# A change to a kernel

A Trainium2 kernel in raw Bass. Each change is traced through the code before it is run; then its result is given, and at the end why.

## The inputs

From the reference program:

~~~python
kernel_name = 'mk_cond_seq_d1_seqx_r4_e9ce3f'
~~~

The reference program's inputs, by name, type and shape:

~~~text
x: float32 [2, 1024, 288]
cond_1152: float32 [2, 288]
L0_cond_w_adaln: float32 [288, 1728]
L0_cond_b_adaln: float32 [1728]
L0_cond_w_qkv: float32 [288, 864]
L0_cond_b_qkv: float32 [864]
L0_cond_w_proj: float32 [288, 288]
L0_cond_b_proj: float32 [288]
L0_cond_w_gate: float32 [288, 4]
L0_cond_w1: float32 [4, 288, 1152]
L0_cond_b1: float32 [4, 1152]
L0_cond_w2: float32 [4, 1152, 288]
L0_cond_b2: float32 [4, 288]
~~~

## The kernel

This version passes the check below. Parts that the changes do not touch are left out, as marked.

~~~python
import math
from contextlib import ExitStack
import concourse.bass as bass
from concourse import mybir
ALU = mybir.AluOpType
ACT = mybir.ActivationFunctionType
AX = mybir.AxisListType
F32 = mybir.dt.float32
F32R = mybir.dt.float32r
F16 = mybir.dt.float16
I32 = mybir.dt.int32
U32 = mybir.dt.uint32
P = 128
B, N, C = 2, 1024, 288
T = B * N
NT = T // P
NH, HD = 16, 18
# ... lines 18 to 20 left out
NG = NH // GH
GG = B * NG
GC = GH * HD
HALF = N // 2
KT = N // P
# ... lines 26 to 53 left out
def split_weights(eng, hi, lo, raw, done):
# ... lines 55 to 58 left out
    for i, q in enumerate((1, 3)):
        s = slice(q * HP, q * HP + REM)
# ... lines 61 to 68 left out
def rounds(*stages, extra=None):
    for r in range(min(0, *(d for d, _ in stages)), NT + max(d for d, _ in stages)):
# ... lines 71 to 75 left out
def build_kernel(nc, x, cond, w_adaln, b_adaln, w_qkv, b_qkv, w_proj, b_proj, w_gate, w1, b1, w2, b2, out):
    outer = ExitStack()
    def sb(stack, name, shape, dt=F32):
        return stack.enter_context(nc.sbuf_tensor(name, shape, dt))
    def far(stack, name, shape, dt=F32):
        return stack.enter_context(nc.sbuf_tensor(name, shape, dt, side="right"))
    def pb(stack, name, shape, dt=F32):
        return stack.enter_context(nc.psum_tensor(name, shape, dt))
    def sem(stack, name):
        return stack.enter_context(nc.semaphore(name))
# ... lines 86 to 126 left out
class OutputTiles:
    BUFS = 4
    def __init__(self, sb, sem, stack, o_dram):
        self.o_dram = o_dram
        self.tiles = sb(stack, "o_in", [P, self.BUFS, 3 * P])
        self.stored = [sem(stack, f"out_st{i}") for i in range(2)]
        self.loaded = [sem(stack, f"o_ld{i}") for i in range(self.BUFS)]
    def load(self, sp, t):
        b, half, qt = t // KT, (t % KT) // QT, t % QT
# ... lines 136 to 143 left out
class LateWeights:
# ... lines 145 to 167 left out
    def projection_weights(self, far, stack, heads):
        words = far(stack, "wp", [P, B * 5 * C], F32R)
# ... lines 170 to 173 left out
        self.wg = far(stack, "wg", [P, 3, HP])
        self.bp_raw = far(stack, "bp_raw", [2 * HP, C])
        self.bp = far(stack, "bp", [2 * HP, B, C], F32R)
        self.ones = far(stack, "ones", [2 * HP, P], F32R)
# ... lines 178 to 203 left out
    def store_expert_biases(self, eng):
        eng.wait_ge(self.tail_ld, 48)
        eng.wait_ge(self.eb_ok, 2)
        for e in range(NE):
            s = slice(e * HT, (e + 1) * HT)
# ... lines 209 to 213 left out
    def load_tail_chunk(self, eng, i):
        c = slice(i * C, (i + 1) * C)
# ... lines 216 to 226 left out
    def store_tail_chunk(self, eng, i):
        c = slice(i * C, (i + 1) * C)
# ... lines 229 to 262 left out
    def load_piece(self, eng, e, i):
# ... lines 264 to 267 left out
        if i < 3:
            c = slice(i * self.PIECE, (i + 1) * self.PIECE)
# ... lines 270 to 274 left out
        else:
            r = slice((i - 3) * self.PIECE, (i - 2) * self.PIECE)
            eng.dma_start(buf[:, :, 0:C], self.w2[e, r].rearrange("(k p) n -> p k n", p=P))\
               .then_inc(self.piece_ld[i % 2], 16)
    def piece(self, e, i):
        (w1s, w2s), raw = self.places[e], self.raw(e, i)
        if i < 3:
            c = slice(i * self.PIECE, (i + 1) * self.PIECE)
            hi, lo = (w[:, :, c] for w in w1s)
        else:
            r = slice(3 * (i - 3), 3 * (i - 2))
# ... lines 286 to 290 left out
    def piece_high(self, act, e, i):
        raw, hi, _ = self.piece(e, i)
# ... lines 293 to 299 left out
    def split_piece(self, pool, e, i):
        raw, hi, _ = self.piece(e, i)
# ... lines 302 to 310 left out
def split_set(eng, wqk, raw, i, steps=range(4), done=0):
    wqk_hi, wqk_lo, _, w_ld, w_split, _ = wqk
# ... lines 313 to 315 left out
    for step in steps:
# ... lines 317 to 321 left out
        else:
            q = (1, 3)[step - 2]
            r = slice(q * HP, q * HP + REM)
# ... lines 325 to 327 left out
class HeadParts:
    Q_LO, Q_HI, K_HI, K_LO = range(4)
    BLOCK = 64
    MAX_ROW = 3 * HD
    STACKS = 3
    def __init__(self, nc, sb, sem, stack, x_hi, x_lo, wqk):
        self.nc, self.x, self.wqk = nc, (x_hi, x_lo), wqk
        self.parts = [sb(stack, f"parts{i}", [P, 4, 2, HALF], F32R) for i in range(2)]
        self.wqk_raw = f32(self.parts[1][:].rearrange("p a b n -> p (a b n)"))[:, 0:6 * C]\
            .rearrange("p (k a n) -> p k a n", k=3, a=2)
        self.stacks = [sb(stack, f"stack{i}", [P, 2, 2, 2, HALF], F32R) for i in range(2)]
        self.proj_f = sb(stack, "proj_f", [P, HALF])
        self.proj_mm = sem(stack, "proj_mm")
        self.proj_ok = sem(stack, "proj_ok")
        self.parts_ok = sem(stack, "parts_ok")
        self.ones_ok = sem(stack, "stack_ones_ok")
        self.stack_ld = [sem(stack, f"stack_ld{h}") for h in range(GH)]
# ... lines 345 to 354 left out
    def ones_rows(self, pool, i):
        for hh in range(2):
            s = slice(hh * self.BLOCK + HP, (hh + 1) * self.BLOCK)
            pool.memset(f32(self.stacks[i][s, :, 1]), 1.0).then_inc(self.ones_ok, 1)
            pool.wait_ge(self.ones_ok, 2 * i + hh + 1)
    def products(self, n, bank, some=slice(0, len(PRODUCTS))):
        _, half, at, width, _, _ = self.unit(n)
        nc, tok = self.nc, (n // len(BATCH_UNITS)) * N + half * HALF
        for i, (xs, xk, ws, wk) in list(enumerate(PRODUCTS))[some]:
            mm = nc.tensor.matmul(bank[0:width], self.wqk[ws][:, wk, at:at + width], self.x[xs][:, xk, tok:tok + HALF],
                                  start=(i == 0), stop=(i == 6))
        return mm
    def multiply(self, n, bank):
        self.products(n, bank[:]).then_inc(self.proj_mm, 1)
    def bias(self, n):
        kind, _, _, width, _, _ = self.unit(n)
        return self.wqk[2][0:width, kind:kind + 1]
    def high(self, act, n, bank):
        _, _, _, width, hi, _ = self.unit(n)
        act.wait_ge(self.proj_mm, n + 1)
        self.nc.scalar.activation(hi, bank[0:width], ACT.Identity, bias=self.bias(n))
    def whole(self, act, n, bank):
# ... lines 377 to 379 left out
        self.nc.scalar.activation(self.proj_f[0:width], bank[0:width], ACT.Identity, bias=self.bias(n))\
            .then_inc(self.proj_ok, 1)
    def low(self, pool, n):
        _, _, _, width, hi, lo = self.unit(n)
        pool.wait_ge(self.proj_ok, n + 1)
        pool.tensor_tensor(lo, self.proj_f[0:width], f32(hi), ALU.subtract).then_inc(self.parts_ok, 1)
    def load_stack(self, eng, g, some=range(GH)):
# ... lines 387 to 389 left out
        for h in some:
# ... lines 391 to 393 left out
            for q, (first, second) in enumerate(kinds):
                row = (h % 2) * self.BLOCK + q * HD
                dst = f32(self.stacks[g % self.STACKS][row:row + HD, h // 2])
                if head < 14:
                    r = slice(head % 7 * HD, head % 7 * HD + HD)
# ... lines 399 to 401 left out
                else:
                    for a, high in enumerate((first == self.Q_HI, second == self.K_HI)):
                        r = slice((2 * a + head - 14) * HD, (2 * a + head - 13) * HD)
# ... lines 405 to 407 left out
def setup(nc, sb, pb, sem, xt, cond, w_adaln, b_adaln, w_qkv, b_qkv, x_hi, x_lo, mod_late, g_mlp, ident, half_neg, v_aug,
# ... lines 409 to 412 left out
    with ctx:
# ... lines 414 to 466 left out
        def _(sp):
            for b in range(B):
                sp.dma_start(cond_t[:, :, b], cond[b].rearrange("(k p) -> p k", p=KC)).then_inc(cond_ld, 16)
            for part, cols in enumerate((slice(0, EARLY), slice(EARLY, MOD))):
# ... lines 471 to 485 left out
        def _(pool):
# ... lines 487 to 494 left out
            def roots(b):
                s = slice(b * KT, (b + 1) * KT)
# ... lines 497 to 499 left out
            def add_shift(t):
# ... lines 501 to 503 left out
                nc.gpsimd.tensor_tensor(h[:, t % 4, 0:C], x_in[:, t], mod_early[:, t // KT, SH_MSA:SH_MSA + C],
# ... lines 505 to 521 left out
        def _(act):
# ... lines 523 to 527 left out
            def normalise(t):
                act.wait_ge(shift_ok, 2 * (t // KT) + 2)
# ... lines 530 to 548 left out
        def _(dve):
# ... lines 550 to 567 left out
            def variances(b):
                s = slice(b * KT, (b + 1) * KT)
                dve.wait_ge(mv_ok, (b + 1) * KT)
                nc.vector.tensor_scalar(veps[:, s], mv[:, s, 1], LN_EPS, None, ALU.add).then_inc(veps_ok, 1)
            def shifts(b):
                s = slice(b * KT, (b + 1) * KT)
# ... lines 574 to 584 left out
            for t in range(KT):
                tile_stats(t)
            for t in range(KT):
# ... lines 588 to 594 left out
            def scale(t):
                dve.wait_ge(xn_ok, t + 1)
                nc.vector.tensor_tensor(x_in[:, t], x_in[:, t], mod_early[:, t // KT, SC_MSA:SC_MSA + C],
                                        ALU.mult).then_inc(xm_ok, 1)
            def low_parts(t):
                s = slice(t * P, (t + 1) * P)
# ... lines 601 to 608 left out
            def beside(r):
                if 2 * B + r < len(MOD_BLOCKS):
                    modulation(2 * B + r)
                for i in (2 * r, 2 * r + 1):
                    if i < KT:
                        tile_stats(KT + i)
                    if 0 <= i - 2 < KT:
                        tile_moments(KT + i - 2)
# ... lines 617 to 622 left out
        def _(pe):
            def modulation(i):
# ... lines 625 to 629 left out
                for k in range(KN):
                    rows = slice(0, KC + (k == KN - 1))
# ... lines 632 to 668 left out
            for _ in range(8):
                nc.tensor.matmul(mod_ps[0][0:7 * HD], wqk_hi[:, 0, 0:7 * HD], x_hi[:, 0, 0:HALF], start=True, stop=True)
STEPS = 2 * KT
# ... lines 672 to 678 left out
def score_item(g, st, h):
    before = sum(GH * STEPS + len(UNITS_IN.get(i, ())) for i in range(g))
    return LEAD_UNITS + before + GH * st + h + sum(st > at for at in UNITS_IN.get(g, ()))
def proj_item(n):
    if n < SETUP_UNITS + LEAD_UNITS:
        return n - SETUP_UNITS
    return next(score_item(g, st, GH - 1) + 1 for g in UNITS_IN for st in UNITS_IN[g] if UNITS_IN[g][st] == n)
class MaxPlan:
    def __init__(self):
        self.lead, self.steps, self.last = [], [[] for _ in range(STEPS * GG)], []
        self.rows_at, self.out_at, self.count, self.block = {}, {}, 0, 0
# ... lines 690 to 693 left out
        for t, items in enumerate(self.steps):
            g, st = t // STEPS, t % STEPS
# ... lines 696 to 699 left out
            if st == KT + 2:
                self.turn(items, "out", 2 * g)
            if st == 2 and g >= 1:
# ... lines 703 to 705 left out
        self.turn(self.last, "out", 2 * GG - 1)
        tail = next(t for t in reversed(range(len(self.steps))) if any(it[1] == "max" for it in self.steps[t])) + 1
        self.tail = score_item(tail // STEPS, tail % STEPS, 0)
        self.last_max = max(it[0] for items in self.steps for it in items if it[1] == "max")
    def maxima(self, items, upto):
        while self.block < min(upto, 2 * GG * BLOCKS):
# ... lines 712 to 714 left out
            items.append((self.count, "max", self.block // BLOCKS, self.block % BLOCKS, n))
            self.block, self.count = self.block + n, self.count + 1
    def turn(self, items, kind, turn):
        (self.rows_at if kind == "rows" else self.out_at)[turn] = self.count
        items.append((self.count, kind, turn, 0, 0))
        self.count += 1
def attention(nc, sb, pb, sem, w_qkv, ident, v_aug, wqk, heads, o_dram, late, outputs_in, mod_late):
    ctx = ExitStack()
    with ctx:
        w_split, parts_ok, stack_ld = wqk[4], heads.parts_ok, heads.stack_ld
        heads.stacks.append(sb(ctx, "stack2", [P, 2, 2, 2, HALF], F32R))
        stack = heads.stacks
# ... lines 727 to 736 left out
        m_ps = [pb(ctx, f"m_ps{i}", [P, 2, HALF]) for i in range(2)]
# ... lines 738 to 740 left out
        max_free = sem(ctx, "max_free")
        rowmax_ok = sem(ctx, "rowmax_ok")
        rows_step = sem(ctx, "rows_step")
        rows_ld = [[sem(ctx, f"rows_ld{i}_{j}") for j in range(PAIRS)] for i in range(2)]
# ... lines 745 to 750 left out
        plan = MaxPlan()
        def max_bank(n):
            return m_ps[n % 2][:, 0]
        def score_bank(k):
            spare = [m_ps[i][:, 1] for i in range(2)]
            first = [s_ps[(plan.tail + i) % S_BANKS][:] for i in range(S_BANKS)]
            return s_ps[k % S_BANKS][:] if k < plan.tail else (first + spare)[(k - plan.tail) % TAIL_BANKS]
        block = ctx.enter_context(nc.Block())
        @block.sync
        def _(sp):
# ... lines 761 to 764 left out
            def load_rows_of_max(g, half):
                sp.wait_ge(max_free, 2 + plan.rows_at[2 * g + half] + 1)
                for j in range(PAIRS):
                    for part, rows in enumerate((rows_hi, rows_lo)):
                        for hh in range(2):
                            row = hh * heads.BLOCK + heads.MAX_ROW + part
                            r = slice((hh * PAIRS + j) * QT, (hh * PAIRS + j + 1) * QT)
                            sp.dma_start(f32(stack[g % heads.STACKS][row:row + 1, j, 0, half])
# ... lines 773 to 775 left out
            def store(g, half):
                sp.wait_ge(max_free, 2 + plan.out_at[2 * g + half] + 1)
# ... lines 778 to 782 left out
            for g in range(GG):
# ... lines 784 to 794 left out
                if g == GG - 2:
                    for h in range(GH):
                        sp.wait_ge(stack_ld[h], heads.stack_count(GG - 1, h))
# ... lines 798 to 800 left out
                if g == GG - 1:
# ... lines 802 to 804 left out
                if g + 1 < GG:
                    load_rows_of_max(g + 1, 0)
                if g + 2 < GG:
                    load_stack(g + 2)
                if g == GG - 2:
                    for i in (2, 3):
                        late.load_piece(sp, 0, i)
            for half in range(2):
                sp.wait_ge(out_st[half], 16 * (GG - 1))
            for t in range(outputs_in.BUFS):
                outputs_in.load(sp, t)
            store(GG - 1, 1)
        @block.gpsimd
        def _(pool):
            def parts(n):
                _, _, _, width, hi, lo = heads.unit(n)
# ... lines 821 to 833 left out
            for g in range(GG - 2):
# ... lines 835 to 847 left out
        def _(act):
# ... lines 849 to 855 left out
            def exponential(g, st, h):
                k = score_item(g, st, h)
                act.wait_ge(slot_mm, k + 1)
                if h == 0:
                    act.wait_ge(pv_free, 16 * g + st + 1)
                nc.scalar.activation(probs[:, st % 2, h], score_bank(k), ACT.Exp, scale=SCALE)\
                  .then_inc(slot_free, 1)
            def out_of_bank(turn):
                act.wait_ge(pv_free, 2 + KT * (turn + 1))
                if turn >= 1:
                    act.wait_ge(max_mm, plan.out_at[turn - 1] + 1)
# ... lines 867 to 870 left out
            for g in range(GG):
                for st in range(STEPS):
                    for h in range(GH):
                        exponential(g, st, h)
                    if st == 0 and g >= 1:
                        out_of_bank(2 * g - 1)
                    if st == KT:
                        out_of_bank(2 * g)
                    if st in UNITS_IN.get(g, {}):
                        project(UNITS_IN[g][st])
            out_of_bank(2 * GG - 1)
        @block.vector
        def _(dve):
            nc.vector.memset(o_ps[:], 0.0).then_inc(zero_ok, 1)
            dve.sem_inc(max_free, 2)
            def maxima(n, turn, first, count):
                half = turn % 2
                dve.wait_ge(max_mm, n + 1)
                nc.vector.tensor_reduce(negmax[:, half, first:first + count], m_ps[n % 2][:], AX.X, ALU.max, negate=True)\
                  .then_inc(max_free, 1)
                if first + count == BLOCKS:
                    dve.wait_ge(max_free, 2 + n + 1)
# ... lines 893 to 895 left out
            def rows(n, turn):
                g, half = turn // 2, turn % 2
                bank = max_bank(n)
# ... lines 899 to 902 left out
                nc.vector.tensor_copy(rows_hi[:], bank[0:GH * QT, 0:P]).then_inc(rows_step, 1)
                dve.wait_ge(rows_step, turn + 1)
                nc.vector.tensor_tensor(rows_lo[:], bank[0:GH * QT, 0:P], f32(rows_hi[:]),
                                        ALU.subtract).then_inc(max_free, 1)
            def normalise(n, turn):
# ... lines 908 to 914 left out
                nc.vector.tensor_tensor(o_norm[:], o[:, :, 0:HD],
                                        rsum[:, half].unsqueeze(2).broadcast_to([P, QT * GH, HD]),
                                        ALU.mult).then_inc(max_free, 1)
            def item(n, kind, turn, first, count):
                if kind == "max":
                    maxima(n, turn, first, count)
                elif kind == "rows":
                    rows(n, turn)
                else:
                    normalise(n, turn)
            for items in (plan.lead, *plan.steps, plan.last):
                for it in items:
                    item(*it)
        @block.tensor
        def _(pe):
            pe.sem_inc(pv_free, 2)
            def project(n, some):
                k = proj_item(n)
                if some.start == 0:
                    pe.wait_ge(w_split, 12)
                    pe.wait_ge(slot_free, k + 1)
                mm = heads.products(n, s_ps[k % S_BANKS][:], some)
                if some.stop == len(PRODUCTS):
                    mm.then_inc(slot_mm, 1)
            def maxima(n, turn, first, count):
                g, half = turn // 2, turn % 2
                s = g % heads.STACKS
                pe.wait_ge(max_free, n + 1)
                for i in range(count):
                    if half == 0 and (first + i) % (BLOCKS // PAIRS) == 0:
                        for hh in range(2):
                            head = 2 * ((first + i) // (BLOCKS // PAIRS)) + hh
                            pe.wait_ge(stack_ld[head], heads.stack_count(g, head))
                    hh, kh, qt, j = ((first + i) % 2, (first + i) // 2 % 2, (first + i) // 4 % QT,
                                     (first + i) // (4 * QT))
                    r = slice(hh * heads.BLOCK, hh * heads.BLOCK + heads.MAX_ROW)
                    mm = nc.tensor.matmul(m_ps[n % 2][:, i], stack[s][r, j, 0, half, qt * P:(qt + 1) * P], stack[s][r, j, 1, kh],
                                          start=True, stop=True)
                mm.then_inc(max_mm, 1)
            def rows(n, turn):
                pe.wait_ge(max_free, n + 1)
                pe.wait_ge(rowmax_ok, turn + 1)
                nc.tensor.transpose(max_bank(n)[0:GH * QT, 0:P], rowmax[:, turn % 2], ident[:]).then_inc(max_mm, 1)
            def outputs(n, turn):
                pe.wait_ge(max_free, n + 1)
                pe.wait_ge(o_evac, turn + 1)
                for t in range(QT):
                    mm = nc.tensor.transpose(max_bank(n)[:, t * P:(t + 1) * P], o_sb[:, t * P:(t + 1) * P],
                                             ident[:])
                mm.then_inc(max_mm, 1)
            def item(n, kind, turn, first, count):
                if kind == "max":
                    maxima(n, turn, first, count)
                elif kind == "rows":
                    rows(n, turn)
                else:
                    outputs(n, turn)
            def scores(g, st, j):
                half, kt, s = st // KT, st % KT, g % heads.STACKS
                if kt == 0:
                    pe.wait_ge(rows_ld[half][j], 64 * (g + 1))
                for hh in range(2):
                    k = score_item(g, st, 2 * j + hh)
                    if k < plan.tail + S_BANKS:
                        pe.wait_ge(slot_free, k + 1)
                    else:
                        pe.wait_ge(slot_free, k + 1 - (TAIL_BANKS - S_BANKS))
                        pe.wait_ge(max_free, 2 + plan.last_max + 1)
                    r = slice(hh * heads.BLOCK, hh * heads.BLOCK + heads.MAX_ROW + 2)
                    nc.tensor.matmul(score_bank(k), stack[s][r, j, 1, kt // QT, (kt % QT) * P:(kt % QT + 1) * P],
                                     stack[s][r, j, 0, half], start=True, stop=True).then_inc(slot_mm, 1)
            def values(g, st):
                half, kt = st // KT, st % KT
                pe.wait_ge(slot_free, S_BANKS + score_item(g, st, GH - 1) + 1)
                if kt == 0:
                    n = 2 * g + half
                    if n == 0:
                        pe.wait_ge(zero_ok, 1)
                    else:
                        pe.wait_ge(o_evac, n)
                tile = (g // NG) * KT + kt
                for h in range(GH):
                    mm = nc.tensor.matmul(o_ps[h * HP:h * HP + HA], v_aug[:, tile, (g % NG) * GH + h],
                                          probs[:, st % 2, h], start=(kt == 0), stop=(kt == KT - 1))
                mm.then_inc(pv_free, 1)
            def busy(bank, count):
# ... lines 1001 to 1006 stand in the diff
                        r = slice(hh * heads.BLOCK, hh * heads.BLOCK + heads.MAX_ROW)
                        nc.tensor.matmul(s_ps[hh][:], stack[0][r, 0, 0, 0, 0:P], stack[0][r, 0, 1, 0], start=True, stop=True)
            busy(0, 8)
            for i, it in enumerate(plan.lead):
                item(*it)
                if i >= 4 + 2 * LEAD_UNITS:
                    if i == 4 + 2 * LEAD_UNITS:
                        pe.wait_ge(slot_free, S_BANKS + 2)
                    busy(1, 2)
                if 3 <= i < 3 + 2 * LEAD_UNITS:
                    unit, second = divmod(i - 3, 2)
                    project(SETUP_UNITS + unit, slice(4, len(PRODUCTS)) if second else slice(0, 4))
            for g in range(GG):
                for st in range(STEPS):
                    items = plan.steps[STEPS * g + st]
                    tail = score_item(g, st, 0) >= plan.tail
                    scores(g, st, 0)
                    if tail:
                        scores(g, st, 1)
                    for it in items[:1]:
                        item(*it)
                    if st >= 1:
# ... lines 1029 to 1034 stand in the diff
                        item(*it)
                    unit = UNITS_IN.get(g, {}).get(st)
                    if unit is not None:
                        project(unit, slice(0, 4))
                    for it in items[2:]:
                        item(*it)
                    if unit is not None:
                        project(unit, slice(4, len(PRODUCTS)))
            values(GG - 1, STEPS - 1)
            busy_at_end(3)
            for it in plan.last:
                item(*it)
            busy_at_end(6)
def between(nc, sb, pb, sem, xt, ot, outputs_in, mod_late, ident, half_neg, xn_dram, gate_bank, logits, late, x1_st):
    ctx = ExitStack()
    DEEP = X1_BUFS
    QUAD = P // HP
    PIECES_FROM = 11
    with ctx:
        o_in = outputs_in.tiles
        sb(ctx, "place1", [P, EXPERT_WORDS], F32R)
        late.w_raw = sb(ctx, "w_raw1", [P, 2, 3, late.PIECE])
        x_t = sb(ctx, "x2_t", [P, 2, QUAD, 3, P])
        gate_t = sb(ctx, "gate_t", [P, 2, P])
        x_in = sb(ctx, "xr", [P, DEEP, C])
        ot_hi = sb(ctx, "ot_hi", [P, 3, 3, P], F32R)
        ot_lo = sb(ctx, "ot_lo", [P, 3, 2, P], F32R)
        x1 = sb(ctx, "x1", [P, DEEP, C])
        stats = sb(ctx, "stats2", [P, 2, 6])
        mv = sb(ctx, "mv2", [P, 4, 2])
        veps = sb(ctx, "veps2", [P, NT])
        rstd = sb(ctx, "rstd2", [P, NT])
        xc = sb(ctx, "xc", [P, 3, C])
        xs = sb(ctx, "xs", [P, 3, C])
        h = sb(ctx, "h2", [P, 4, 3 * P])
        to_ps = [pb(ctx, f"to_ps{i}", [P, 3, P]) for i in range(3)]
        y_ps = [pb(ctx, f"y_ps{i}", [P, 512]) for i in range(2)]
        tx_ps = [pb(ctx, f"tx_ps{i}", [P, 3, P]) for i in range(2)]
        quad_ps, back_ps = gate_bank[:, 0:P], gate_bank[:, P:2 * P]
        xr_ld = [sem(ctx, f"xr_ld{i}") for i in range(DEEP)]
        xn_st = [sem(ctx, f"xn_st{i}") for i in range(4)]
        h_one = sem(ctx, "h_one")
        orem_ok = sem(ctx, "orem_ok")
        to_mm = sem(ctx, "to_mm")
        ohi_ok = sem(ctx, "ohi_ok")
        olo_ok = sem(ctx, "olo_ok")
        y_mm = sem(ctx, "y_mm")
        x1_ok = sem(ctx, "x1_ok")
        stat_ok = sem(ctx, "stat_ok2")
        mv_ok = sem(ctx, "mv_ok2")
        veps_ok = sem(ctx, "veps_ok2")
        rstd_ok = sem(ctx, "rstd_ok2")
        xc_ok = sem(ctx, "xc_ok")
        xs_ok = sem(ctx, "xs_ok")
        h_ok = sem(ctx, "h_ok2")
        rem_ok = sem(ctx, "rem_ok2")
        tx_mm = sem(ctx, "tx_mm")
        xt_ok = sem(ctx, "xt_ok2")
        quad_mm = sem(ctx, "quad_mm")
        quad_ok = sem(ctx, "quad_ok")
        block = ctx.enter_context(nc.Block())
        @block.sync
        def _(sp):
            def load(t):
                if t >= 4:
                    sp.wait_ge(to_mm, t - 3)
                    if t == KT:
                        for half in range(2):
                            sp.wait_ge(outputs_in.stored[half], 16 * GG)
                    outputs_in.load(sp, t)
            def load_x(t):
                if t >= DEEP:
                    sp.wait_ge(x1_ok, t - DEEP + 1)
                sp.dma_start(x_in[:, t % DEEP], xt[:, t]).then_inc(xr_ld[t % DEEP], 16)
            def store(t):
                sp.wait_ge(x1_ok, t + 1)
                sp.dma_start(ot[:, t], x1[:, t % DEEP]).then_inc(x1_st[t % DEEP], 16)
            def store_row(t):
                sp.wait_ge(rem_ok, t + 1)
                sp.dma_start(xn_dram[:, t], h[:, t % 4]).then_inc(xn_st[t % 4], 16)
            def piece(r):
# ... lines 1116 to 1124 left out
        def _(pool):
# ... lines 1126 to 1131 left out
            def add_shift(t):
# ... lines 1133 to 1136 left out
                nc.gpsimd.tensor_tensor(h[:, t % 4, 0:C], xs[:, t % 3], mod_late[:, t // KT, SH_MLP:SH_MLP + C],
# ... lines 1138 to 1144 left out
        def _(act):
# ... lines 1146 to 1179 left out
        def _(dve):
# ... lines 1181 to 1199 left out
            def variance_and_centre(t):
# ... lines 1201 to 1205 left out
                nc.vector.scalar_tensor_tensor(out=xc[:, t % 3], in0=x1[:, t % DEEP], scalar=mv[:, t % 4, 0:1],
                                               in1=mod_late[:, t // KT, SC_MLP:SC_MLP + C],
# ... lines 1208 to 1221 left out
        def _(pe):
# ... lines 1223 to 1229 left out
            def project(t):
# ... lines 1231 to 1236 left out
                nc.tensor.matmul(y_ps[t % 2][:, 0:C], late.ones[:], late.bp[:, t // KT], start=True, stop=False)
                for i, (xs, xk, ws, wk) in enumerate(PRODUCTS):
                    mm = nc.tensor.matmul(y_ps[t % 2][:, 0:C], (ot_hi, ot_lo)[xs][:, t % 3, xk],
                                          (late.wp_hi, late.wp_lo)[ws][t // KT][:, wk],
# ... lines 1241 to 1271 left out
def mixture(nc, sb, pb, sem, out, xn_dram, g_mlp, ident, gate_bank, logits, late, weights, add_st):
# ... lines 1273 to 1280 left out
    with ctx:
# ... lines 1282 to 1295 left out
        with routing:
# ... lines 1297 to 1316 left out
            count = routing_buffer("r_count", [NE])
# ... lines 1318 to 1344 left out
            hot_b = routing_buffer("r_hot_b", [2, KT, P], F16)
# ... lines 1346 to 1402 left out
        def _(sp):
# ... lines 1404 to 1410 left out
        def _(pool):
# ... lines 1412 to 1476 left out
        def _(act):
# ... lines 1478 to 1515 left out
        def _(dve):
# ... lines 1517 to 1520 left out
            for i in range(NE):
                for js, beat in ((slice(0, i), ALU.is_gt), (slice(i + 1, NE), ALU.is_ge)):
# ... lines 1523 to 1537 left out
            nc.vector.tensor_reduce(count[:], chosen[:], AX.X, ALU.add).then_inc(count_ok, 1)
# ... lines 1539 to 1614 left out
            by_row = [P, KT, P]
            for i in range(2 * NE):
                if i >= 2:
                    dve.wait_ge(table_mm, i - 1)
                rows = row_of[:, i // 2, (i % 2) * KT:(i % 2 + 1) * KT]
# ... lines 1620 to 1638 left out
            nc.vector.tensor_scalar(ids_b[:], idx[:], KT, None, ALU.bitwise_and).then_inc(ids_ok, 1)
# ... lines 1640 to 1648 left out
            def x_low(j):
                rem = slice(2 * HP, BIAS_AT)
# ... lines 1651 to 1654 left out
            def hidden_low(j):
                for c in range(UP):
                    s = slice(3 * c, 3 * (c + 1))
# ... lines 1658 to 1688 left out
        def _(pe):
# ... lines 1690 to 1692 left out
            nc.tensor.matmul(counts[:, 0:NE], before[:], count[:], start=True, stop=True)
            nc.tensor.matmul(counts[:, NE:2 * NE], ones[:], count[:], start=True, stop=True).then_inc(count_mm, 1)
            for i in range(2 * NE):
                pe.wait_ge(hot_ok, i + 2)
                for j in range(KT):
                    k, t = i // 2, (i % 2) * KT + j
# ... lines 1699 to 1778 left out
~~~

## The check

Each version is built for the chip and then run in the instruction-level simulator with its race detector on. The run must end, and the outputs must be finite and agree with the reference within bounds. A version can fail by a data race, a semaphore race, a deadlock, NaN or inf, wrong values, a read of memory that it has not written, or a refusal by the build. The simulator fills memory that was never written with NaN and refuses most reads of bytes that still belong to an earlier tile. The race detector takes semaphore waits and drains, with what follows from them, as order. Queue order serves between TensorE's matmuls and transposes, except in the row-tile case below; on another engine it does not order a compute instruction's write after an earlier compute instruction's read, whatever the distance. It also counts as data races, when nothing orders them, two engines on one PSUM bank and 32-partition quadrant, reads included; two matmuls from different row tiles of one tiling mode into one bank and quadrant; and two Pool instructions in which different Q7 cores both read or both write the same 16 partitions, the cores being counted from each operand's start partition. A wait on an engine's compute instruction covers its earlier compute instructions. Most reads of SBUF or PSUM bytes last written under another tensor's name are refused, padding included.

## Change 1, to the kernel above

~~~diff
--- before.py
+++ after.py
@@ -1001,6 +1001,12 @@
                 for _ in range(count):
                     nc.tensor.matmul(s_ps[bank][0:7 * HD], wqk[0][:, 0, 0:7 * HD], heads.x[0][:, 0, 0:HALF], start=True,
                                      stop=True)
+            def busy_in_tail(count):
+                bank = m_ps[plan.out_at[2 * GG - 1] % 2][:, 0]
+                pe.wait_ge(max_free, 2 + plan.rows_at[2 * GG - 1] + 1)
+                for _ in range(count):
+                    r = slice(0, heads.MAX_ROW)
+                    nc.tensor.matmul(bank, stack[0][r, 0, 0, 0, 0:P], stack[0][r, 0, 1, 0], start=True, stop=True)
             def busy_at_end(count):
                 for _ in range(count):
                     for hh in range(2):
@@ -1029,6 +1035,8 @@
                         values(g, st - 1)
                     elif g >= 1:
                         values(g - 1, STEPS - 1)
+                    if tail and st >= KT:
+                        busy_in_tail(2)
                     if not tail:
                         scores(g, st, 1)
                     for it in items[1:2]:
~~~

### Trace

1. Hunk by hunk.
 - Hunk 1 defines `busy_in_tail(count)`. TensorE waits on `max_free`, then runs `count` matmuls from `stack[0]` rows 0:54 into `m_ps[plan.out_at[2 * GG - 1] % 2][:, 0]`.
 - Hunk 2 calls it twice-wide (`count` 2) in each step with `tail and st >= KT`, after `values` and before `items[1:2]`. No wait is removed and no buffer added.

2. Shapes. `m_ps[i]` is [128, 2, 512] fp32, 4 KiB per partition, so each `[:, 0]` is one 2 KiB bank. MAX_ROW = 3*18 = 54. The stationary operand is [54, 128], the moving one [54, 512], the output [128, 512]: one full bank. Both operands are F32R in SBUF, the same slices that `busy_at_end` uses with hh = 0. Legal.

3. Does the bank hold live scores in the tail? `score_bank` adds `spare = [m_ps[i][:, 1] for i in range(2)]`, the second bank of each pair, plus `s_ps`. The filler uses index 0, so ScalarE's `exponential` never reads the filler's bank. Closed by that `spare` line.

4. Who else uses the bank? Plan items write `m_ps[n % 2]`. Call L = `out_at[2*GG-1]`; `self.turn(self.last, "out", 2 * GG - 1)` makes it the final count. In the last group, `if st == KT + 2: self.turn(items, "out", 2 * g)` gives turn 2*GG-2. After it there can be no max (the tail lies past the last), and the rows of half 1 must precede st = KT, because `scores` there waits `rows_ld[half][j]`. So that item is L-1, in the other bank. DVE's `normalise` of L-1 may run beside the filler without meeting it.

5. Item L-2 shares the filler's bank. Which is it? The candidates are the rows of turn 2*GG-1 (count R) and the out of turn 2*GG-3, which `if st == 2 and g >= 1` appears to place at step 2. If R = L-2, the added wait `2 + R + 1` is exactly met by the `max_free` increment on `rows_lo`, DVE's last read of the bank. If R came before that out, R = L-3 and the wait would miss the reader of L-2.

6. Placement of R. The lines adding rows turns are left out. Maxima of turn 2*GG-1 come last, and they are followed by their rows. Steps are spread across the plan; with the lead taking the first turn, the rest run at about two items a step and end in the first half of the last group, well after step 2. That gives out 2*GG-3, maxima, rows, out 2*GG-2, L, hence R = L-2. Supported by the pacing, not printed outright.

7. Can the new wait hang? In the last group at st = KT, `scores(g, st, 0)` already waits `rows_ld[1][0]` at 64*GG. Those loads are issued behind `sp.wait_ge(max_free, 2 + plan.rows_at[2 * g + half] + 1)` for the same turn. So the value has been reached before the filler's wait. A hang needs `tail` to be true in group GG-2 at st >= KT with rows 2*GG-1 not yet issued; the pacing of step 6 puts the tail in the last group.

8. Reads of `stack[0]`. Are the bytes written and stable? The last loads are for groups up to GG-1 by `load_stack(g + 2)`, and TensorE waited `stack_ld` in `maxima` for each. Rows 0:54 stop before rows 54 and 55, where `rows_ld` DMAs land. `busy_at_end` reads the same slices later, under the same name, so nothing reuses them in between on this path. If the last group lay in slot 0, TensorE would only be reading it too.

9. Row tiles. The Trainium skill says two TensorE writes from different row tiles into one bank and quadrant collide. The filler always starts at row 0; scores at row 64 go to `s_ps` or `[:, 1]`. Earlier `maxima` writes from row 64 were already consumed by DVE. The final transposes use all 128 rows, another tiling mode, and TensorE matmuls complete in program order.

10. Final `outputs(L)` waits `max_free` L+1, then its transposes overwrite the filler before `normalise` reads after `max_mm`. The filler increments no semaphore, so every count stays as before, and its values reach no output.

11. Weighing. The riskiest access is the filler's write against DVE's last read of the bank; the `max_free` wait on `rows_at[2 * GG - 1]` covers it when the rows are item L-2, as the pacing suggests. The residual risk is a PSUM race if the hidden plan orders them otherwise. Forecast: it should pass.

Verdict before the run: it passes the check (chance of passing: 84 in 100).

### Result

The version passed the check. It also gave the right result on a Trainium2 chip.

## Why change 1 passed

A near version failed with a data race:

~~~text
PsumBankConflict: PSUM bank conflict (core 0): DVE READ(m_ps1) and the earlier PE WRITE(m_ps1) both use PSUM bank 5, partitions 0-31, and nothing orders them: the earlier instruction is PE instruction #1900 and engine DVE is only synchronized with PE instructions through #1894.
Prior Instruction I-6139 :  PE Matmult out=[dt.float32@m_ps1_set:[[1024, 128], [1, 512]]] in=[dt.float32r@stack0_set+1024:[[4096, 54], [1, 512]], dt.float32r@stack0_set:[[4096, 54], [1, 128]]] start_tensor_calc=True stop_tensor_calc=True tile_size=(64, 128) tile_position=(0, 0) 
[cut]
~~~

From that version to this one:

~~~diff
--- before.py
+++ after.py
@@ -1004,4 +1004,5 @@
             def busy_in_tail(count):
                 bank = m_ps[plan.out_at[2 * GG - 1] % 2][:, 0]
+                pe.wait_ge(max_free, 2 + plan.rows_at[2 * GG - 1] + 1)
                 for _ in range(count):
                     r = slice(0, heads.MAX_ROW)
@@ -1035,7 +1036,7 @@
                     elif g >= 1:
                         values(g - 1, STEPS - 1)
-                    if tail:
+                    if tail and st >= KT:
                         busy_in_tail(2)
-                    else:
+                    if not tail:
                         scores(g, st, 1)
                     for it in items[1:2]:
~~~

The filler shares a bank with DVE's late work: `bank = m_ps[plan.out_at[2 * GG - 1] % 2][:, 0]` is also the bank of every plan item of that parity. The line that states the needed order is `pe.wait_ge(max_free, 2 + plan.rows_at[2 * GG - 1] + 1)`. That value is reached only by the `max_free` increment on DVE's `rows_lo` subtraction, its last read in that rows item, so DVE's earlier items are finished too.

The near version had no such wait and started at `if tail:`. Its message names a filler matmul on `m_ps1`, 54 rows from `stack0`, and a DVE read of the same bank that was synchronized only through PE #1894, while the filler was #1900. Likely the read is that of the last rows item; the message does not print the DVE instruction.

`st >= KT` makes the wait safe in the last group, and there it gives the same order even without the wait: `scores` at `kt == 0` has already waited `rows_ld[half][j]` for `64 * (g + 1)`, and those loads wait for the same `max_free` value. The two runs do not separate the wait from this condition. The later out item in the bank is ordered by `max_mm`; the lines of DVE's `normalise` that would hold that wait are left out. Of `m_ps`, `exponential` reads only the spare `[:, 1]` banks.

The rule comes from the message and the check; the Trainium skill also says that TensorE and VectorE on one bank and quadrant collide.

The trace in hindsight. Steps 5 and 10 decided it: the wait covers DVE's last read before the filler, and `max_mm` orders the read after it. Step 7 shows that in the last group the same order already comes through `rows_ld`. Step 6 rested on left-out plan lines and an estimated pace, and step 5 took the content of the `st == 2` branch as "appears". The pass settles the doubt that an unwaited DVE reader of the filler's bank remains, and the doubt in step 7 about a hang, for this plan. The exact order R = L-2 is not printed by any message. `m_ps1` in the message shows that L is odd.

To carry over. When filler matmuls are added into a PSUM bank that another engine still evacuates, check that TensorE waits for that engine's last read there before the filler, and that the waited value is reached without later TensorE work.
